# A change to a kernel

A Trainium2 kernel in raw Bass. Each change is traced through the code before it is run; then its result is given, and at the end why.

## The inputs

From the reference program:

~~~python
kernel_name = 'mk_adj_preln_d4_adj_r2_88bc3b'
~~~

The reference program's inputs, by name, type and shape:

~~~text
x: float32 [1354, 512]
adj: float32 [1354, 1354]
L1_gnn_adj_scaling_factor: float32 []
L1_gnn_weight: float32 [512, 512]
L1_gnn_wgt_alpha: float32 []
L1_gnn_act_alpha: float32 []
L1_gnn_act_alpha2: float32 []
L2_gnn_W1: float32 [512, 64]
L2_gnn_W2: float32 [64, 64]
L2_gnn_W3: float32 [512, 64]
L2_gnn_U1_0: float32 [512, 512]
L2_gnn_U1_1: float32 [512, 512]
L2_gnn_U2_0: float32 [512, 512]
L2_gnn_U2_1: float32 [512, 512]
L2_gnn_gamma: float32 [512]
L2_gnn_beta: float32 [512]
L3_gnn_W: float32 [8, 512, 64]
L3_gnn_a1: float32 [8, 64]
L3_gnn_a2: float32 [8, 64]
L3_gnn_W1: float32 [256, 512]
L3_gnn_b1: float32 [256]
L3_gnn_W2: float32 [128, 256]
L3_gnn_b2: float32 [128]
L3_gnn_W3: float32 [256, 128]
L3_gnn_b3: float32 [256]
L3_gnn_W4: float32 [512, 256]
L3_gnn_b4: float32 [512]
~~~

## The kernel

This version passes the check below. Parts that the changes do not touch are left out, as marked.

~~~python
import concourse.bass as bass
from concourse import mybir
F32 = mybir.dt.float32
BF16 = mybir.dt.bfloat16
ALU = mybir.AluOpType
ACT = mybir.ActivationFunctionType
AX_X = mybir.AxisListType.X
N, D, P = 1354, 512, 128
NT = -(-N // P)
NP = NT * P
DC = D // P
HEADS, HD, ATTN = 8, 64, 64
# ... lines 13 to 25 left out
def build(nc, ins, out, spill, rows_dram):
    sem_names = """
# ... lines 28 to 36 left out
        x3_ready x_back h4_ready h4_turned h4_copied wh_done wh_kept wa_done wa_kept scores_done scores_kept mask_sign
# ... lines 38 to 42 left out
    S = {n: nc.alloc_semaphore(n) for n in sem_names}
# ... lines 44 to 108 left out
    a_left = view(oE + 9 * NP // 2, NP)
    q16 = view(oE + 11 * NP // 2, NT * D // 2).bitcast(BF16).rearrange("p (t d) -> p t d", d=D)
    mean_var = view(oQS + 80, 2 * NT).rearrange("p (t j) -> p t j", j=2)
    SPLIT_AT = (3, 5, 7)
    BLOCKS_AT = (6, 8, 10)
    ROWS_IN = (192, 160)
    ROWS_AGAIN = (288, 240)
    ROWS_LAST = (384, 320)
    mneg = view(oE, NT * NP // 2).bitcast(BF16).rearrange("p (t n) -> p t n", n=NP)
    maskT = view(oE + NT * NP // 2, NT * NP // 2).bitcast(BF16).rearrange("p (t n) -> p t n", n=NP)
    gamma_b = view(oU + 2048, D)
    beta_b = view(oHT, D)
    Wa = view(oU + 2560, DC * 16).rearrange("p (c j) -> p c j", j=16)
    mask_raw = [QKT, view(oU + 2624, NP)]
    WT = view(oF[2], DC * D).rearrange("p (q d) -> p q d", d=D)
    a_heads = view(oF[2] + DC * D, 4 * DC).rearrange("p (q s u) -> p q s u", s=2, u=2)
    Wcat = view(oU, 2048).rearrange("p (c d) -> p c d", d=D)
    Wh = F[2]
    encT = view(oF[1], DC * NP).rearrange("p (c n) -> p c n", n=NP)
    AB = [[view(oF[3] + (2 * b + i) * NP, N) for i in range(2)] for b in range(2)]
    DB = [view(oF[3] + b * NP, N) for b in range(2)]
    WS = [view(oU + b * NP, NP).rearrange("p (k m) -> p k m", m=P) for b in range(2)]
    oC = oF[3] + 3 * NP
    junk = [view(o + i * 704, N // 2).bitcast(BF16) for o, m in ((oST, 4), (oF[3] + 2 * NP, 2), (oXA, 1), (oHT, 1), (oWQK, 1)) for i in range(m)]
    junk.append(ps[:, 1536:1536 + N])
    TP = [view(o + b * NP, N) for o in (oST, oE) for b in range(2)]
    PP = [view(o + b * NP, N) for o in (oPT, oE + 2 * NP) for b in range(2)]
    BY_VECTOR = (3, 7)
    BY_POOL = [k for k in range(NT) if k not in BY_VECTOR]
    HEAD_BANKS = 5
    low = ps[:, 5 * 512:5 * 512 + N]
    sums = QKT[:, 0:N]
    heads2 = view(oE + 4 * NP, N)
    neg = view(oXA, N)
    inv = neg
    by_node = view(oXA + 1408, 2 * NT).rearrange("p (u k) -> p u k", u=2)
    both = view(oHT + 704, NT * 16).rearrange("p (t j) -> p t j", j=16)
    es, ed = both[:, :, 0:HEADS], both[:, :, HEADS:16]
    ed8 = view(oL + 88, NT * HEADS).rearrange("p (t h) -> p t h", h=HEADS)
    ed2 = view(oL + 176, NT * HEADS).rearrange("p (t h) -> p t h", h=HEADS)
    Dm = view(oC + 200, NT * HEADS).rearrange("p (t h) -> p t h", h=HEADS)
    c1 = view(oC + 300, NT * HEADS).rearrange("p (t h) -> p t h", h=HEADS)
    c2 = view(oC + 400, NT * HEADS).rearrange("p (t h) -> p t h", h=HEADS)
    abc = view(oC + 500, NT * 16).rearrange("p (t j) -> p t j", j=16)
    o1T = view(oE, 2 * NP).rearrange("p (m n) -> p m n", n=NP)
    o2T = view(oE + 2 * NP, NP)
    o3T = view(oE + 3 * NP, 2 * NP).rearrange("p (m n) -> p m n", n=NP)
    m1 = view(oF[3], 1024).rearrange("p (c m) -> p c m", m=256)
    m2 = view(oF[3] + 1024, 256).rearrange("p (c m) -> p c m", m=128)
    m3 = view(oF[3] + 1280, 256)
    m4 = view(oF[3] + 1536, 1024).rearrange("p (c m) -> p c m", m=512)
    b4b = view(oU + 2 * NP, 512)
    bcols = view(oU + 2 * NP + 512, 8)
    def tiles(body, after_two=None):
        def run(e):
            body(0, 0, 0)
            body(1, 1, 0)
            if after_two:
                after_two()
            with e.Fori(1, NT // 2) as p:
                body(2 * p, 0, p)
                body(2 * p + 1, 1, p)
            body(NT - 1, 0, NT // 2)
        return run
    def two_back(e, sem, t, base=0):
        if not isinstance(t, int) or t >= 2:
            e.wait_ge(sem, t + (base - 1))
    def ring_free(e, sem, h, k):
        if h * NT + k >= 4:
            e.wait_ge(sem, h * NT + k + 1 - (3 if k < 3 else 4))
    def score_cols(first, last):
        start = 0 if first == NT - 1 else first if first < 4 else first - 4
        at_ = (7 if first == NT - 1 else 2) * 512 + 16 * start
        return ps[:, at_:at_ + 16 * (last - first)]
    def head_bank(h, c):
        return bank((3 * h + c) % HEAD_BANKS)
    def width(r):
        return 2.0 ** -min(r + 1, ROUNDS)
    def col(c, t):
        return c[:, bass.ds(t, 1)]
# ... lines 189 to 195 stand in the diff
    G0_KEPT = [4, 6, 7, 9, 11, 12, 14, 16, 17, 19, 21]
    G1_KEPT = [5, 7, 8, 10, 12, 13, 15, 17, 18, 20, 21]
# ... lines 198 to 203 stand in the diff
    HANDED = {1: (8, 16)}
    LEADS = [(s, g, t, r) for s in range(2) for g in range(2) for r in range(ROUNDS)
             for t in ([HANDED[s][0]] if g and s in HANDED and r >= HANDED[s][1] else []) + list(LEAD_ROWS[s][g])]
    FIRST = {(s, g): min(n for n, x in enumerate(LEADS) if x[:2] == (s, g)) for s in range(2) for g in range(2)}
    AFTER = {(s, g): 1 + max(n for n, x in enumerate(LEADS) if x[:2] == (s, g)) for s in range(2) for g in range(2)}
    def moves_to(n):
        return sum(1 for x in LEADS[:n] if x[3] < ROUNDS - 1)
    def trial_before(n):
        s, g, t, r = LEADS[n]
        return LEADS.index((s, g, t, r - 1)) if (s, g, t, r - 1) in LEADS else None
    block = nc.Block()
    with block:
        @block.sync
        def _(e):
            def at_block(t, b):
                e.dma_start(ST[b], ins["adjT_blocks"][bass.ds(t, 1), :, :].rearrange("o p n -> (o p) n")).then_inc(S[f"at{b}_in"], 16)
            def split_block(t):
                if t >= 2:
                    e.wait_ge(S["a_rest"], t - 1)
                e.dma_start(PT[t % 2], ins["adjT_blocks"][t:t + 1, :, :].rearrange("o p n -> (o p) n")).then_inc(S[f"row{t % 2}_in"], 16)
            def load_at_blocks(used, first=0):
                for t in range(first, NT):
                    two_back(e, S[used], t)
                    at_block(t, t % 2)
            e.dma_start(w1t, ins["W1T"]).then_inc(S["attn_w_in"], 16)
            e.dma_start(w2, ins["L2_gnn_W2"]).then_inc(S["attn_w_in"], 16)
            e.dma_start(WQK[:, :, ATTN:], ins["L2_gnn_W3"].rearrange("(c p) m -> p c m", p=P)).then_inc(S["attn_w_in"], 16)
            e.dma_start(beta_b, ins["beta_b"]).then_inc(S["beta_in"], 16)
            e.dma_start(F[0], ins["x"].rearrange("(t p) d -> p t d", p=P)).then_inc(S["x_in"], 16)
            for t in range(NT):
                b = t % 2
                if t >= 2:
                    e.wait_ge(S["deg_done"], t - 1)
                    e.wait_ge(S["rsum_done"], t - 1)
                e.dma_start(ST[b], ins["adj_rows"][t * P:(t + 1) * P, :]).then_inc(S[f"row{b}_in"], 16)
                e.dma_start(PT[b], ins["adjT_rows"][t * P:(t + 1) * P, :]).then_inc(S[f"row{b}_in"], 16)
            e.dma_start(scal[:, 0:5], ins["scalars"]).then_inc(S["scal_in"], 16)
            e.dma_start(w_raw.rearrange("p (c d) -> p c d", d=D), ins["L1_gnn_weight"].rearrange("(c p) d -> p c d", p=P)).then_inc(S["w_in"], 16)
            e.wait_ge(S["deg_done"], NT)
            e.wait_ge(S["rsum_done"], NT)
            for t in range(NT):
                two_back(e, S["p1_product"], t)
                at_block(t, t % 2)
                if t == 1:
                    split_block(0)
                    split_block(1)
                if t in BLOCKS_AT:
                    split_block(2 + BLOCKS_AT.index(t))
            e.wait_ge(S["q_a"], 1)
            e.dma_start(U[:, 0], ins["L2_gnn_U1_0"].rearrange("(c p) d -> p c d", p=P)).then_inc(S["u_in"], 16)
            e.dma_start(U[:, 1], ins["L2_gnn_U1_1"].rearrange("(c p) d -> p c d", p=P)).then_inc(S["u_in"], 16)
            e.wait_ge(S["p1_product"], NT)
            at_block(0, 0)
            at_block(1, 1)
            for t in range(2 + len(BLOCKS_AT), NT):
                split_block(t)
            e.wait_ge(S["x_beta"], NT)
            e.dma_start(spill.rearrange("(t p) d -> p t d", p=P), F[0]).then_inc(S["x_spilled"], 16)
            load_at_blocks("p3_product", 2)
            e.wait_ge(S["g0_done"], NT)
            e.wait_ge(S["g1_done"], NT)
            e.dma_start(U[:, 0], ins["L2_gnn_U2_0"].rearrange("(c p) d -> p c d", p=P)).then_inc(S["u_in"], 16)
            e.dma_start(U[:, 1], ins["L2_gnn_U2_1"].rearrange("(c p) d -> p c d", p=P)).then_inc(S["u_in"], 16)
            e.wait_ge(S["att_done"], NT)
            load_at_blocks("p4_product")
            e.wait_ge(S["xu_done"], NT)
            e.wait_ge(S["g2_done"], NT)
            e.dma_start(gamma_b, ins["gamma_b"]).then_inc(S["gam_in"], 16)
            e.dma_start(F[1], spill.rearrange("(t p) d -> p t d", p=P)).then_inc(S["x_back"], 16)
            e.wait_ge(S["p4_product"], NT)
            e.dma_start(WT, ins["WT"].rearrange("p (q d) -> p q d", d=D)).then_inc(S["wcat_in"], 16)
            e.dma_start(a_heads, ins["a_heads"].rearrange("p (q s u) -> p q s u", s=2, u=2)).then_inc(S["wcat_in"], 16)
            e.dma_start(Wcat, ins["Wcat"].rearrange("(c p) m -> p c m", p=P)).then_inc(S["wcat_in"], 16)
            for t in range(NT):
                two_back(e, S["mask_sign"], t)
                e.dma_start(mask_raw[t % 2], ins["adj_rows"][t * P:(t + 1) * P, :]).then_inc(S[f"row{t % 2}_in"], 16)
            e.wait_ge(S["pt_turned"], 2 * NT)
            def load_mask_t(t):
                if t >= 2:
                    e.wait_ge(S["mask_sign"], NT + t - 1)
                e.dma_start(PT[t % 2], ins["adjT_rows"][t * P:(t + 1) * P, :]).then_inc(S[f"row{t % 2}_in"], 16)
            load_mask_t(0)
            load_mask_t(1)
            e.wait_ge(S["ed_row"], 1)
            e.dma_start(rows_dram[0:8, :], QKT[0:8, :]).then_inc(S["rows_out"], 16)
            e.wait_ge(S["rows_out"], 16)
            for b in range(2):
                e.dma_start(DB[b], rows_dram[b:b + 1, 0:N].to_broadcast([P, N])).then_inc(S[f"db{b}_in"], 16)
            for h in range(2, HEADS):
                for t in range(2 + 4 * (h - 2), min(2 + 4 * (h - 1), NT)):
                    load_mask_t(t)
                e.wait_ge(S["dmax_kept"], h - 1)
                e.dma_start(DB[h % 2], rows_dram[h:h + 1, 0:N].to_broadcast([P, N])).then_inc(S[f"db{h % 2}_in"], 16)
            e.wait_ge(S["ab_rows"], 1)
            e.dma_start(rows_dram[8:24, :], QKT[0:16, :]).then_inc(S["ab_out"], 16)
            e.wait_ge(S["ab_out"], 16)
            def load_ab(h, b):
                for i in range(2):
                    e.dma_start(AB[b][i], rows_dram[bass.ds(h + 8 + 8 * i, 1), 0:N].to_broadcast([P, N])).then_inc(S[f"ab{b}_in"], 16)
            load_ab(0, 0)
            load_ab(1, 1)
            end_stage(e, 10)
            def inverse_rows(pair):
                mine = rows_dram[2 * pair:2 * pair + 2, :]
                e.wait_ge(S["pads_ready"], 5)
                e.wait_ge(S["head_kept"], 12 * (pair + 1))
                for u in range(2):
                    e.dma_start(mine[u:u + 1, :], QKT[u * HD:u * HD + 1, :]).then_inc(S["sums_out"], 16)
                e.wait_ge(S["sums_out"], 48 * pair + 32)
                e.dma_start(by_node, mine.rearrange("u (p k) -> p u k", k=NT)).then_inc(S["sums_in"], 16)
                e.wait_ge(S["inverses"], pair + 1)
                e.dma_start(mine.rearrange("u (p k) -> p u k", k=NT), by_node).then_inc(S["sums_out"], 16)
                e.wait_ge(S["sums_out"], 48 * (pair + 1))
                if pair:
                    e.wait_ge(S["enc_ready"], pair)
                for u in range(2):
                    e.dma_start(inv[u * HD:(u + 1) * HD, :], mine[u:u + 1, 0:N].to_broadcast([HD, N])).then_inc(S["inv_in"], 16)
            for h in range(2, HEADS):
                e.wait_ge(S["p_exp"], (h - 1) * NT)
                load_ab(h, h % 2)
                if h % 2:
                    inverse_rows(h // 2 - 1)
            e.wait_ge(S["p_exp"], (HEADS - 1) * NT)
            e.dma_start(m1, ins["M1"].rearrange("(c p) m -> p c m", p=P)).then_inc(S["mlp_in"], 16)
            e.dma_start(m2, ins["M2"].rearrange("(c p) m -> p c m", p=P)).then_inc(S["mlp_in"], 16)
            e.dma_start(m3, ins["M3"]).then_inc(S["mlp_in"], 16)
            e.dma_start(m4, ins["M4"].rearrange("(c p) m -> p c m", p=P)).then_inc(S["mlp_in"], 16)
            e.dma_start(b4b, ins["b4_b"]).then_inc(S["mlp_in"], 16)
            e.dma_start(bcols[:, 0:5], ins["bcols"]).then_inc(S["mlp_in"], 16)
            full = NT - 1
            for a, z in ((0, full // 2), (full // 2, full)):
                e.wait_ge(S["out_ready"], z)
                e.dma_start(out[a * P:z * P, :].rearrange("(t p) d -> p t d", p=P), F[0][:, a:z, :]).then_inc(S["out_stored"], 16)
            e.wait_ge(S["out_ready"], NT)
            e.dma_start(out[full * P:N, :], F[0][0:N - full * P, full, :]).then_inc(S["out_stored"], 16)
            e.wait_ge(S["out_stored"], 48)
        @block.gpsimd
        def _(e):
            e.memset(ident, 0.0).then_inc(S["const_id0"], 1)
            e.memset(identb, 0.0).then_inc(S["const_id0"], 1)
            e.memset(ones, 1.0).then_inc(S["const_id0"], 1)
            e.memset(far, FAR).then_inc(S["const_id0"], 1)
            e.wait_ge(S["const_id0"], 3)
            e.affine_select(out=ident, in_=ident, compare_op=ALU.not_equal, fill=1.0, base=0,
                            pattern=[[-1, P]], channel_multiplier=1).then_inc(S["const_ready"], 1)
            e.affine_select(out=identb, in_=identb, compare_op=ALU.not_equal, fill=1.0, base=0,
                            pattern=[[-1, P]], channel_multiplier=1).then_inc(S["const_ready"], 1)
            e.wait_ge(S["beta_in"], 16)
            for t in range(NT):
                e.wait_ge(S["h3_ready"], t + 1)
                e.tensor_tensor(out=F[0][:, t, :], in0=F[0][:, t, :], in1=beta_b, op=ALU.add).then_inc(S["x_beta"], 1)
            e.wait_ge(S["ln_tile"], 2 * NT)
            for b in range(2):
                e.memset(PT[b][:, N:NP], 0.0).then_inc(S["pads_ready"], 1)
                e.memset(QS[b][0:ATTN, :], 0.0).then_inc(S["pads_ready"], 1)
            ops = [0]
            def step(ins_):
                ops[0] += 1
                ins_.then_inc(S["ctl"], 1)
                e.wait_ge(S["ctl"], ops[0])
            for s in range(2):
                e.wait_ge(S["exp_done"], NT * (s + 1))
                for g, rows in enumerate(LEAD_ROWS[s]):
# ... lines 367 to 384 left out
        def _(e):
            roots = [0]
            def root_of(width_, first=0):
                roots[0] += 1
                e.wait_ge(S["sqrt_in"], roots[0])
                e.activation(root[:, first:first + width_], rad[:, first:first + width_], ACT.Sqrt).then_inc(S["sqrt_out"], 1)
# ... lines 391 to 397 left out
            root_of(NT)
            h0 = norm_relu("h0_ready", 0)
            for t in range(NT):
# ... lines 401 to 406 left out
                root_of(1, t)
            root_of(1)
# ... lines 409 to 422 left out
            for t in range(NT):
                if t:
                    copy_xi(t - 1)
                root_of(1, t)
# ... lines 427 to 439 left out
            for t in range(NT):
                if t + 3 < NT:
                    split_high(t + 3)
                root_of(1, t)
# ... lines 444 to 477 left out
                             accum_out=signs[:, t:t + 1]).then_inc(S["act_sum"], 1)
            def excess(n):
                t = LEADS[n][2]
                if n:
                    e.wait_ge(S["act_sum"], 2 * n)
                e.activation(ACT_SCRATCH[1], E[:, t, :], ACT.Relu, bias=mid[:, t:t + 1],
                             accum_out=bound[:, t:t + 1]).then_inc(S["act_sum"], 1)
            def judge(n):
                t = LEADS[n][2]
                e.wait_ge(S["tally"], n + 1)
                e.wait_ge(S["act_sum"], 2 * n + 2)
                e.activation(ge[:, t:t + 1], bound[:, t:t + 1], ACT.Sign, scale=-1.0, bias=Fm[:, t:t + 1]).then_inc(S["verdict"], 1)
            def move(n):
                t, r = LEADS[n][2:]
                e.wait_ge(S["verdict"], n + 1)
                e.activation(mid[:, t:t + 1], ge[:, t:t + 1], ACT.Identity, scale=width(r + 1),
                             bias=mid[:, t:t + 1]).then_inc(S["lead_moved"], 1)
            def lead(s, g, visit):
                first, after = FIRST[s, g], AFTER[s, g]
                above(first)
                for n in range(first, after):
                    if n > first:
                        judge(n - 1)
                    excess(n)
                    if n > first and LEADS[n - 1][3] < ROUNDS - 1:
                        move(n - 1)
                    if n + 1 < after:
                        above(n + 1)
                    visit(n - FIRST[s, 0])
                judge(after - 1)
            def turned(s, t):
                e.wait_ge(S["pt_turned"], NT * s + t + 1)
                if s or t >= 2:
                    e.wait_ge(S["att_done"], NT * s + t - 1)
                e.activation(ST[t % 2], ps[:, 0:NP], ACT.Copy).then_inc(S["pt_copied"], 1)
            def scaled(t):
                e.wait_ge(S["att_done"], t + 1)
                e.wait_ge(S["rk_ready"], t + 1)
                if t >= 2:
                    e.wait_ge(S["xa_turned"], t - 1)
                e.activation(XA[t % 2], bank(6 + t % 2), ACT.Identity, scale=rk[:, t:t + 1]).then_inc(S["xa_ready"], 1)
            def xa_turned(t):
                e.wait_ge(S["xa_turned"], t + 1)
                e.activation(F[3][:, t, :], bank(6 + t % 2), ACT.Copy).then_inc(S["xa_copied"], 1)
            def scores(t):
                e.wait_ge(S["qk2_done"], t + 1)
                e.activation(QKT[:, t * P:(t + 1) * P], bank(6 + t % 2, P), ACT.Copy).then_inc(S["qk2_kept"], 1)
            def keep_g0(t):
                e.wait_ge(S["g0_done"], t + 1)
                e.activation(F[2][:, t, :], bank((6, 0)[t % 2]), ACT.Copy).then_inc(S["g0_kept"], 1)
            def keep_g1(t):
                e.wait_ge(S["g1_done"], t + 1)
                e.activation(F[3][:, t, :], bank((7, 1)[t % 2]), ACT.Copy).then_inc(S["g1_kept"], 1)
            def keep_xu(t):
                if t == 0:
                    e.wait_ge(S["x_spilled"], 16)
                e.wait_ge(S["xu_done"], t + 1)
                e.activation(F[0][:, t, :], bank(t % 2), ACT.Copy).then_inc(S["xu_kept"], 1)
            def keep_g2(t):
                e.wait_ge(S["g2_done"], t + 1)
                e.activation(F[3][:, t, :], bank(2), ACT.Copy).then_inc(S["g2_kept"], 1)
            def visit_first(slot):
                for t in range(NT):
                    if G0_KEPT[t] == slot:
                        keep_g0(t)
                    if G1_KEPT[t] == slot:
                        keep_g1(t)
                if slot in TURNED[0]:
                    turned(0, TURNED[0].index(slot))
                if slot in SCALED:
                    scaled(SCALED.index(slot))
                if slot in XA_TURNED:
                    xa_turned(XA_TURNED.index(slot))
                if slot in SCORES:
                    scores(SCORES.index(slot))
            def visit_second(slot):
                for t in range(NT):
                    if XU_KEPT[t] == slot:
                        keep_xu(t)
                    if G2_KEPT[t] == slot:
# ... lines 558 to 563 stand in the diff
            stage_q(0, 0, 0)
            tiles(softmax(0))(e)
            lead(0, 0, visit_first)
            lead(0, 1, visit_first)
            for t in range(len(SCALED), NT):
                xa_turned(t - 1)
                scores(t - 1)
                if t < NT - 1:
                    turned(0, t + 1)
                scaled(t)
            xa_turned(NT - 1)
            scores(NT - 1)
            e.wait_ge(S["qk2_kept"], NT)
            stage_q(1, 0, 0)
            tiles(softmax(1))(e)
            lead(1, 0, visit_second)
            lead(1, 1, visit_second)
            def mask_signs(t):
                e.wait_ge(S[f"row{t % 2}_in"], ROWS_AGAIN[t % 2] + 16 * (t // 2 + 1))
                e.wait_ge(S["keep_ready"], NT + (704 * (t + 1) - 1) // N + 1)
                e.activation(mneg[:, t, :], mask_raw[t % 2], ACT.Sign).then_inc(S["mask_sign"], 1)
            def mask_far(t):
                e.wait_ge(S["mask_sign"], t + 1)
                e.activation(mneg[:, t, :], mneg[:, t, :], ACT.Identity, scale=-FAR, bias=far).then_inc(S["mask_done"], 1)
            def mask_t_signs(t):
                e.wait_ge(S[f"row{t % 2}_in"], ROWS_LAST[t % 2] + 16 * (t // 2 + 1))
                e.wait_ge(S["keep_ready"], 2 * NT)
                e.activation(maskT[:, t, :], PT[t % 2], ACT.Sign).then_inc(S["mask_sign"], 1)
            def mask_t_far(t):
                e.wait_ge(S["mask_sign"], NT + t + 1)
                e.activation(maskT[:, t, :], maskT[:, t, :], ACT.Identity, scale=-FAR, bias=far).then_inc(S["mask_done"], 1)
            def masks(first, last):
                mask_signs(first)
                for t in range(first + 1, last):
                    mask_signs(t)
                    mask_far(t - 1)
                mask_far(last - 1)
            def h4(group, first, last):
                e.wait_ge(S["ln_affine"], group + 2)
                for t in range(first, last):
                    e.activation(F[1][:, t, :], F[0][:, t, :], ACT.Relu, scale=col(lna, t), bias=col(lnb, t)).then_inc(S["h4_ready"], 1)
            def keep_h4(t):
                e.wait_ge(S["h4_turned"], t + 1)
                e.activation(F[1][:, t, :], bank(t % 2), ACT.Copy).then_inc(S["h4_copied"], 1)
            def keep_scores(first, last):
                e.wait_ge(S["scores_done"], last)
                e.activation(both[:, first:last, :].rearrange("p t j -> p (t j)"), score_cols(first, last), ACT.Copy).then_inc(S["scores_kept"], 1)
# ... lines 611 to 631 stand in the diff
            h4(1, 4, 7)
            root_of(2, 7)
            root_of(1, 9)
            h4(2, 7, 9)
            keep_h4(4)
            keep_h4(5)
            keep_h4(6)
            root_of(1, 9)
            keep_h4(7)
            root_of(1, 10)
            h4(3, 9, 10)
            keep_h4(8)
            root_of(1, 10)
            keep_h4(9)
            keep_scores(4, 10)
            h4(4, 10, NT)
            keep_h4(10)
            keep_scores(10, NT)
            e.wait_ge(S["ed_turned"], 1)
            e.activation(QKT[0:8, :], ps[0:8, 1536:1536 + NP], ACT.Copy).then_inc(S["ed_row"], 1)
            mask_t_signs(0)
            for t in range(1, NT):
                mask_t_signs(t)
                keep_wh(t - 1)
                mask_t_far(t - 1)
            keep_wh(NT - 1)
            mask_t_far(NT - 1)
            e.wait_ge(S["ab_turned"], 1)
            e.wait_ge(S["rows_out"], 16)
            e.activation(QKT[0:16, :], ps[0:16, 0:NP], ACT.Copy).then_inc(S["ab_rows"], 1)
            end_stage(e, 10)
            def head(h):
                b = h % 2
                if h >= 2:
                    e.wait_ge(S["p_used"], NT * (h - 1))
                e.activation(WS[b][:, :, b * HD:(b + 1) * HD], Wh[:, :, h * HD:(h + 1) * HD], ACT.Copy).then_inc(S["wh_staged"], 1)
                for k in range(NT):
                    if k in BY_VECTOR:
                        e.wait_ge(S["t_masked_own"], h * len(BY_VECTOR) + (BY_VECTOR.index(k) + 1))
                    else:
                        e.wait_ge(S["t_masked"], h * len(BY_POOL) + (BY_POOL.index(k) + 1))
                    ring_free(e, S["p_used"], h, k)
                    e.activation(PP[k % 4], TP[k % 4], ACT.Exp, bias=ed2[:, k, h:h + 1]).then_inc(S["p_exp"], 1)
                    if k == 1 and h:
                        keep_head(h - 1)
                if h >= 2 and b == 0:
                    elu(h // 2 - 1)
            def keep_head(h):
                b = h % 2
                e.wait_ge(S["p_used"], NT * (h + 1))
                if b == 0 and h:
                    e.wait_ge(S["enc_ready"], h // 2)
                mine, other = slice(b * HD, (b + 1) * HD), slice((1 - b) * HD, (2 - b) * HD)
                for c, (a, z) in enumerate(CHUNKS):
                    e.activation(sums[mine, a:z], head_bank(h, c)[other, 0:z - a], ACT.Copy).then_inc(S["head_kept"], 1)
                    e.activation(heads2[mine, a:z], head_bank(h, c)[mine, 0:z - a], ACT.Copy).then_inc(S["head_kept"], 1)
            def elu(pair):
                e.wait_ge(S["ev_c"], pair + 1)
                e.activation(neg, neg, ACT.Exp).then_inc(S["ev_exp"], 1)
            for h in range(HEADS):
                head(h)
            keep_head(HEADS - 1)
            elu(HEADS // 2 - 1)
            e.wait_ge(S["mlp_in"], 96)
            for m in range(2):
                e.wait_ge(S["o1_done"], m + 1)
                e.activation(o1T[:, m, :], ps[:, m * 1536:m * 1536 + NP], ACT.Relu, bias=bcols[:, m:m + 1]).then_inc(S["o1_kept"], 1)
            e.wait_ge(S["o2_done"], 1)
            e.activation(o2T, ps[:, 0:NP], ACT.Relu, bias=bcols[:, 2:3]).then_inc(S["o2_kept"], 1)
            for m in range(2):
                e.wait_ge(S["o3_done"], m + 1)
                off = (1 - m) * 1536
                e.activation(o3T[:, m, :], ps[:, off:off + NP], ACT.Relu, bias=bcols[:, 3 + m:4 + m]).then_inc(S["o3_kept"], 1)
        @block.vector
        def _(e):
            chain = [0]
            roots = [0]
            def link(ins_):
                chain[0] += 1
                ins_.then_inc(S["link"], 1)
# ... lines 712 to 1130 left out
        def _(e):
# ... lines 1132 to 1215 left out
            def project(acc, turned, weights):
                for c in range(DC):
                    last = e.matmul(acc, turned[:, c, :], weights[:, c, :], start=(c == 0), stop=(c == DC - 1))
# ... lines 1219 to 1466 left out
~~~

## The check

Each version is built for the chip and then run in the instruction-level simulator with its race detector on. The run must end, and the outputs must be finite and agree with the reference within bounds. A version can fail by a data race, a semaphore race, a deadlock, NaN or inf, wrong values, a read of memory that it has not written, or a refusal by the build. The simulator fills memory that was never written with NaN and refuses most reads of bytes that still belong to an earlier tile.

## Change 1, to the kernel above

~~~diff
--- before.py
+++ after.py
@@ -189,7 +189,7 @@
     def end_stage(e, i):
         e.drain().then_inc(stage[i], 1)
         e.wait_ge(stage[i], 5)
-    TURNED = ([58, 60, 86, 88, 91, 94], [58, 60, 87, 90, 92, 95])
+    TURNED = ([58, 60, 86, 88, 91, 94], [58, 60, 85, 88, 91, 95, 99, 102])
     SCALED = [61, 64, 89, 92, 95]
     XA_TURNED = [62, 87, 90, 93]
     SCORES = [64, 89, 92, 95]
@@ -198,6 +198,7 @@
     XU_KEPT = [7, 12, 17, 22, 27, 32, 37, 42, 46, 51, 56]
     G2_KEPT = [8, 13, 18, 23, 28, 33, 38, 42, 47, 52, 57]
     TURN_LATER = (1,)
+    ROOT_SLOT = 100
     WA_KEPT = 70
     LATE_TURNS = range(0, 4)
     P_ADDED = ([8, 9, 10, 11, 11, 12, 13, 14, 15], [2, 3, 4, 6, 7, 9, 11, 12, 14, 15])
@@ -558,6 +559,8 @@
                         keep_g2(t)
                 if slot in TURNED[1]:
                     turned(1, TURNED[1].index(slot))
+                if slot == ROOT_SLOT:
+                    root_of(4, 0)
                 if slot == WA_KEPT:
                     e.wait_ge(S["wa_done"], 1)
                     e.activation(Wa.rearrange("p c j -> p (c j)"), ps[:, 0:DC * 16], ACT.Copy).then_inc(S["wa_kept"], 1)
@@ -611,21 +614,18 @@
             def keep_wh(t):
                 e.wait_ge(S["wh_done"], t + 1)
                 e.activation(Wh[:, t, :], bank(t % 2), ACT.Copy).then_inc(S["wh_kept"], 1)
-            masks(0, 4)
-            turned(1, 6)
-            root_of(4, 0)
-            masks(4, 7)
-            turned(1, 7)
-            masks(7, 10)
+            masks(0, 3)
             turned(1, 8)
             root_of(4, 0)
             root_of(3, 4)
-            masks(10, NT)
+            masks(3, 6)
             turned(1, 9)
+            masks(6, 9)
             h4(0, 0, 4)
             for t in LATE_TURNS:
                 keep_h4(t)
             keep_scores(0, 4)
+            masks(9, NT)
             turned(1, 10)
             root_of(3, 4)
             root_of(2, 7)
~~~

### Trace

1. Hunks in order.
 - `TURNED[1]` grows from six slots to eight: 85 replaces 87, 91 replaces 90, 95 replaces 92, and 99 and 102 are added. It touches PSUM banks 0 to 2, `ST`, `pt_turned`, `att_done`, `pt_copied`.
 - `ROOT_SLOT = 100` is a new name.
 - `visit_second` gains `root_of(4, 0)` at slot 100: `rad`, `root`, `sqrt_in`, `sqrt_out`.
 - The tail after the second lead loses `turned(1, 6)`, `turned(1, 7)` and one `root_of(4, 0)`. Its mask groups become 0–3, 3–6, 6–9, 9–11, and the last moves behind `keep_scores(0, 4)`: `mneg`, `mask_raw`, `mask_sign`, `mask_done`.

2. Is every `turned(1, t)` still issued once and in order? The index list gives slot 58→0, 60→1, 85→2, 88→3, 91→4, 95→5, 99→6, 102→7. The tail then issues 8, 9, 10. That is eleven, ascending, with no slot repeated, so `.index(slot)` finds each. `pt_copied` rises by the same eleven.

3. Do slots 99, 100 and 102 exist? `visit(n - FIRST[s, 0])` runs for each lead of s=1, through g=1. The number of slots comes from `LEAD_ROWS` and `ROUNDS`, whose lines are left out. The old list reached 95. `HANDED = {1: (8, 16)}` adds `ROUNDS - 16` extra visits for s=1 only, so the second stage gets more visits if `LEAD_ROWS` is alike for both stages. An unreached slot would lose a turn and hang, but no printed line shows that.

4. Buffers for the moved turns. `turned(1, 6)` waits `pt_turned >= 11+7 = 18`, then `att_done >= 11+6-1 = 16`, then writes `ST[0]` from `ps[:, 0:NP]`. Tile 4 in `ST[0]` is attention product 15 of the running count, so 16 covers it with one to spare. `turned(1, 7)` waits 19 and 17 and writes `ST[1]`, last used by tile 5, product 17. Both carry their own waits, which moved with them. For tile 4 the count is: products 1 to 11 belong to s=0, tile 4 of s=1 is product 16, so 16 is exact; the phrase with one to spare is wrong, and 16 is the needed value.

5. Other readers of banks 0 to 2 in `visit_second`: `keep_xu` ends at slot 56, `keep_g2` at 57, and `wa_kept` reads bank 0 at slot 70. All stand before 85 on the queue, and turns 0 and 1 still precede slot 70. The TensorE write order is not altered. The new turns fall after these reads, and `pt_turned` gates each.

6. Order of square roots. `root_of` numbers itself: `roots[0] += 1` and `e.wait_ge(S["sqrt_in"], roots[0])`. The number is taken when the code is emitted, and the lead emits before the tail. Old tail sequence: (4,0), (4,0), (3,4), (3,4), (2,7). New sequence: (4,0) at slot 100, then (4,0), (3,4), (3,4), (2,7). The widths and columns match request by request, so the requester's side stays consistent.

7. Can the root at slot 100 block for ever? Formerly the first root stood behind `turned(1, 6)` and `masks(0, 4)`, after the whole lead. Now it stands behind `turned(1, 6)` at slot 99, with leads 101 and up and the last `judge` still to come. A cycle needs the requester to wait, directly or through other engines, for something that Activation issues after slot 100, such as those verdicts, `turned(1, 7)` or `mask_done`, before raising this `sqrt_in`. The VectorE lines are left out. The data asked for, the norm over tiles 0 to 3, depends on attention products of early tiles; columns 0:4 do not by their nature need rows 8 to 10. The old order put only `turned(1, 6)` between the lead and this root, which is kept ahead of it. The program order on VectorE remains the open risk.

8. Does `turned(1, 7)` need a lead row of group 1? Row 8 is the handed row in group 1. Tiles 6 and 7 precede it. Which rows are in group 1 is on an unseen line; nothing printed puts 6 or 7 there.

9. Does the Sqrt between lead activations disturb them? It writes `root[:, 0:4]`, while the lead uses `mid`, `ge`, `bound`, `Fm`, `signs`. The Trainium skill says the function-table load is placed by the compiler back end before an activation that needs it, so Sqrt among Sign and Relu costs time rather than values.

10. Masks against `E`. `mneg[t]` spans 704 words from `oE`. `mask_signs` waits `keep_ready >= NT + (704*(t+1)-1)//1354 + 1`: t=0 gives 12, t=2 gives 13, t=5 gives 15, t=8 gives 15 (6335//1354 = 4), wait of 11+4+1 = 16 in fact; t=10 gives 11+5+1 = 17. For t=5, 4223//1354 = 3, so 15 stands. The wait is inside the function and follows each mask wherever it is placed.

11. Mask loads. SP waits `mask_sign >= t-1` before load t. Loads 9 and 10 need 8 and 9; `masks(6, 9)` raises the count to 9 before `h4`. So SP issues all eleven loads and moves on to `pt_turned >= 22`, without needing masks 9 and 10. Then `masks(9, NT)` waits only for rows and kept scores. `turned(1, 10)` follows, and VectorE's tile 10 needs no printed mask.

12. Do delayed masks 9 and 10 collide? They read `mask_raw[1]` at `oU + 2624` and `QKT`. `QKT[0:8]` is overwritten by `ed_row` later on the same queue, and `mask_far(10)` waits `mask_sign >= 11` first, so the read has completed. `mask_t_signs` counts from `NT + t + 1`, still after all eleven. `mneg[9:11]` ends at `oE + 7744`, where `maskT` begins. `h4` and `keep_h4` touch `F[0]`, `F[1]` and banks 0 and 1; no mask touches these.

13. Tail turns. `turned(1, 9)` still precedes `keep_h4` 0 to 3 and `keep_scores(0, 4)`, and `turned(1, 10)` still follows them, so TensorE's use of banks 0 to 2 keeps its alternation. `masks` in between uses no PSUM.

14. Weighing: every moved access carries its wait, and the counted sequences match. The riskiest new access is `root_of(4, 0)` at slot 100, closed as to order by `e.wait_ge(S["sqrt_in"], roots[0])`. A hang remains possible through unseen VectorE order or slot count. The forecast is a pass, with deadlock as the leading alternative.

Verdict before the run: it passes the check (chance of passing: 70 in 100).

### Result

The version failed with a semaphore race.

~~~text
SemaphoreRace: SP (I-221) increments semaphore 113:row0_in from 384 to 400 and is not ordered after Activation (I-4100)'s wait for it >= 384, which can be met by SP (I-219) (incremented it to 384) and also by this update: on hardware the wait may pass after either.
~~~

## Trying a fix

I-221 is SP's `load_mask_t(0)`, which raises `row0_in` to 400. I-4100 is `mask_signs(10)`: its threshold is 288 + 16 * 6 = 384, reached by I-219, the `mask_raw` load of tile 10. Between both loads SP waits only for `pt_turned >= 22`. Previously `masks(10, NT)` preceded `turned(1, 9)`, whose copy likely gated the TensorE turn of tile 10 and so ordered mask 10 before that wait. Moving `masks(9, NT)` behind `keep_scores(0, 4)` broke this chain. Tile 9 has the same slip: its `row1_in` wait for 240 + 16 * 5 = 320 can meet `load_mask_t(1)`'s 336. SP must see both mask reads finished first. One wait for `mask_sign >= NT` before both loads covers both and keeps the new mask order.

~~~diff
--- before.py
+++ after.py
@@ -280,4 +280,5 @@
                 e.dma_start(mask_raw[t % 2], ins["adj_rows"][t * P:(t + 1) * P, :]).then_inc(S[f"row{t % 2}_in"], 16)
             e.wait_ge(S["pt_turned"], 2 * NT)
+            e.wait_ge(S["mask_sign"], NT)
             def load_mask_t(t):
                 if t >= 2:
~~~

The eleventh `mask_sign` comes from `mask_signs(10)`, after the Activation waits for 320 and 384, so both later row increments are ordered. The twelfth needs `row0_in >= 400`, which follows the new wait. No cycle shows: all eleven `mask_raw` loads stand before it on SP, and masks 9 and 10 need nothing that SP issues later. The remaining risk is a second fault in left-out VectorE or TensorE lines; a pass is likelier. Chance of passing: 80 in 100.

The patched version passed the check.

The pass confirms that the wait for 11 orders both loads; the patched version was not run on a chip. The message names only `row0_in`; the slip of tile 9 on `row1_in` is read from the code. The patch cures the fault and keeps every moved line. It gives up the overlap of `load_mask_t(0)` and `load_mask_t(1)` with the last signs. "SP must see both mask reads finished first" is too strong: ordering after both waits, or after the increments that they count, suffices, and `masks(9, NT)` ahead of `turned(1, 9)` likely gives the former. The gate on that turn is a guess at left-out lines.

## Why change 1 failed

An increment that a wait did not count is safe when it is ordered after that wait, or after the increments that the wait counted. Two DMAs on one semaphore, whose packets may be spread over several engines, do not give the second order by themselves. The message states the outcome: either update can meet the wait. Before the change, the order very likely came by way of the turns: turn 10 reuses `ps[:, 0:NP]` and would wait for an earlier copy out of it, which stood behind masks 9 and 10 on the Activation queue; the TensorE lines are left out.

The Trainium skill's page "DMA: Bandwidth & Descriptors" records such harm on trn2: two DMAs in flight on one semaphore can fill the count with early engines' increments, so the Sign could read part of `mask_raw[0]` stale (not run).

The trace in hindsight. Step 11 missed the fault. Its statement that SP moves on to `pt_turned >= 22`, "without needing masks 9 and 10", is true and is the fault's opening. The step does not look at the loads that SP issues next, although the lines of `load_mask_t` are printed, with the `if t >= 2` that leaves loads 0 and 1 without a `mask_sign` wait.

Step 12 checked the delayed masks for bytes, not for their row semaphores. Step 13 noted that `masks` uses no PSUM, but not that its old place before `turned(1, 9)` likely ordered it ahead of the last turn. Step 14's "every moved access carries its wait" is true but not enough, since later increments of the same semaphore must also be ordered after that wait or after the increments it counts. The riskiest move was that of `masks(9, NT)`, not the root at slot 100.

Step 4's "product 15" was corrected to 16 within the step, and the t=8 value in step 10 to 16. Three slips without effect on the result were left standing. Step 1 pairs the slots wrongly: by index, 85 replaces 87, 88 replaces 90, 91 replaces 92, and 95 stays. Step 7 says that only `turned(1, 6)` stood between the lead and the first root, but `masks(0, 4)` stood there too, as the same step says earlier. Step 11 says that `masks(9, NT)` "waits only for rows and kept scores", but `mask_signs` also waits for `keep_ready`, and `mask_far` for `mask_sign`. The hang feared in steps 3 and 7 does not occur in the patched version, which leaves the slots and `ROOT_SLOT` alone.

To carry over. When a consumer of DMA loads is moved later on its queue, find each later DMA that increments the same semaphore and check that its increment is ordered after the consumer's wait, or after the increments which that wait counts, even if it writes another buffer.
